# Moving the query and key norm roots to the Pool engine as a power, with the query sums, the router's row norms and the PSUM bank order rescheduled

A Trainium2 kernel in raw Bass, reviewed for correctness before it was run.

## The reference

~~~python
import numpy as np
import jax
import jax.numpy as jnp
def _softmax(x, axis=-1):
    return jax.nn.softmax(x, axis=axis)
def _gelu(x):
    return jax.nn.gelu(x, approximate=True)
def _silu(x):
    return jax.nn.silu(x)
def _sigmoid(x):
    return jax.nn.sigmoid(x)
def _layernorm(x, axis=-1, eps=1e-05):
    m = jnp.mean(x, axis=axis, keepdims=True)
    v = jnp.var(x, axis=axis, keepdims=True)
    return (x - m) / jnp.sqrt(v + eps)
def _scatter_add(tgt, idx, src, axis=0):
    return tgt.at[idx].add(src)
def _segment_sum(src, seg, n):
    return jax.ops.segment_sum(src, seg, n)
kernel_name = 'mk_seq_preln_d1_jaxref_r8_2951e1'
def setup_inputs(seed: int=0):
    np.random.seed(seed)
    _w = jnp.asarray
    def _L0_attn_setup():
        import jax, jax.numpy as jnp
        import numpy as np
        DIM = 128
        HEADS = 16
        DIM_HEAD = 64
        SCALE = 16.0
        EPS = 1e-05
        def layernorm(x, g):
            mean = jnp.mean(x, axis=-1, keepdims=True)
            var = jnp.var(x, axis=-1, keepdims=True)
            return (x - mean) * jax.lax.rsqrt(var + EPS) * g
        def l2norm(t):
            return t / jnp.maximum(jnp.linalg.norm(t, axis=-1, keepdims=True), 1e-12)
        key = jax.random.key(seed)
        ks = jax.random.split(key, 5)
        inner = HEADS * DIM_HEAD
        x = jax.random.normal(ks[0], (2, 256, DIM), dtype=jnp.float32)
        Wq = jax.random.normal(ks[1], (inner, DIM), dtype=jnp.float32) * 0.02
        Wkv = jax.random.normal(ks[2], (2 * DIM_HEAD, DIM), dtype=jnp.float32) * 0.02
        Wout = jax.random.normal(ks[3], (DIM, inner), dtype=jnp.float32) * 0.02
        g1 = jnp.ones((DIM,), dtype=jnp.float32)
        g2 = jnp.ones((DIM,), dtype=jnp.float32)
        return {'x': x, 'g1': g1, 'Wq': Wq, 'Wkv': Wkv, 'Wout': Wout, 'g2': g2}
    _L0_attn_in = _L0_attn_setup()
    def _L0_ffn_setup():
        import jax, jax.numpy as jnp
        import numpy as np
        import math
        N_EXP = 8
        TOP_K = 2
        CAPACITY_FACTOR = 1.25
        def _capacity(num_tokens):
            cap = math.floor(TOP_K * CAPACITY_FACTOR * num_tokens / N_EXP)
            cap += cap % 2
            return int(cap)
        key = jax.random.key(seed)
        k1, k2, k3, k4 = jax.random.split(key, 4)
        B, C, d = (4, 128, 128)
        x = jax.random.normal(k1, (B, C, d), dtype=jnp.float32)
        w_g = jax.random.normal(k2, (d, N_EXP), dtype=jnp.float32) * 0.02
        c_fc = jax.random.normal(k3, (N_EXP, d, 4 * d), dtype=jnp.float32) * 0.02
        c_proj = jax.random.normal(k4, (N_EXP, 4 * d, d), dtype=jnp.float32) * 0.02
        return {'x': x, 'w_g': w_g, 'c_fc': c_fc, 'c_proj': c_proj}
    _L0_ffn_in = _L0_ffn_setup()
    _d = {'L0_attn_x': _L0_attn_in['x'], 'L0_attn_g1': _L0_attn_in['g1'], 'L0_attn_Wq': _L0_attn_in['Wq'], 'L0_attn_Wkv': _L0_attn_in['Wkv'], 'L0_attn_Wout': _L0_attn_in['Wout'], 'L0_attn_g2': _L0_attn_in['g2'], 'L0_ffn_w_g': _L0_ffn_in['w_g'], 'L0_ffn_c_fc': _L0_ffn_in['c_fc'], 'L0_ffn_c_proj': _L0_ffn_in['c_proj']}
    _x0 = _d['L0_attn_x']
    _d['L0_attn_x'] = jax.random.normal(jax.random.fold_in(jax.random.key(seed), 1), (8, 512, 128), dtype=_x0.dtype)
    del _x0
    return _d
def reference(L0_attn_x, L0_attn_g1, L0_attn_Wq, L0_attn_Wkv, L0_attn_Wout, L0_attn_g2, L0_ffn_w_g, L0_ffn_c_fc, L0_ffn_c_proj):
    def _L0_attn_ref(x, g1, Wq, Wkv, Wout, g2):
        import jax, jax.numpy as jnp
        import numpy as np
        DIM = 128
        HEADS = 16
        DIM_HEAD = 64
        SCALE = 16.0
        EPS = 1e-05
        def layernorm(x, g):
            mean = jnp.mean(x, axis=-1, keepdims=True)
            var = jnp.var(x, axis=-1, keepdims=True)
            return (x - mean) * jax.lax.rsqrt(var + EPS) * g
        def l2norm(t):
            return t / jnp.maximum(jnp.linalg.norm(t, axis=-1, keepdims=True), 1e-12)
        b, n, _ = x.shape
        xn = layernorm(x, g1)
        q = xn @ Wq.T
        kv = xn @ Wkv.T
        k, v = (kv[..., :DIM_HEAD], kv[..., DIM_HEAD:])
        q = q.reshape(b, n, HEADS, DIM_HEAD).transpose(0, 2, 1, 3)
        q = q * SCALE
        q, k = (l2norm(q), l2norm(k))
        srt = np.sqrt(SCALE).astype(np.float32)
        q, k = (q * srt, k * srt)
        sim = jnp.einsum('bhid,bjd->bhij', q, k)
        max_neg = -jnp.finfo(sim.dtype).max
        causal_mask = jnp.triu(jnp.ones((n, n), dtype=bool), 1)
        sim = jnp.where(causal_mask, max_neg, sim)
        attn = jax.nn.softmax(sim.astype(jnp.float32), axis=-1).astype(sim.dtype)
        out = jnp.einsum('bhij,bjd->bhid', attn, v)
        out = out.transpose(0, 2, 1, 3).reshape(b, n, HEADS * DIM_HEAD)
        out = out @ Wout.T
        return layernorm(out, g2)
    def _L0_ffn_ref(x, w_g, c_fc, c_proj):
        import jax, jax.numpy as jnp
        import numpy as np
        import math
        N_EXP = 8
        TOP_K = 2
        CAPACITY_FACTOR = 1.25
        def _capacity(num_tokens):
            cap = math.floor(TOP_K * CAPACITY_FACTOR * num_tokens / N_EXP)
            cap += cap % 2
            return int(cap)
        B, C, d = x.shape
        T = B * C
        cap = _capacity(T)
        xt = x.reshape(T, d)
        logits = xt @ w_g
        top_v, top_i = jax.lax.top_k(logits, TOP_K)
        full = jnp.full_like(logits, -jnp.inf)
        full = full.at[jnp.arange(T)[:, None], top_i].set(top_v)
        probs = jax.nn.softmax(full, axis=-1)
        exp_mask = jax.nn.one_hot(top_i, N_EXP, dtype=jnp.int32)
        exp_mask = jnp.transpose(exp_mask, (1, 0, 2))
        exp_rank = jnp.cumsum(exp_mask.reshape(TOP_K * T, N_EXP), axis=0) - 1
        exp_rank = exp_rank.reshape(TOP_K, T, N_EXP)
        exp_mask = exp_mask * (exp_rank < cap).astype(jnp.int32)
        exp_rank = jnp.sum(exp_mask * exp_rank, axis=-1)
        exp_weights = exp_mask.astype(x.dtype) * probs[None]
        rank_oh = jax.nn.one_hot(exp_rank, cap, dtype=x.dtype)
        cb_weight = jnp.einsum('kte,ktc->tec', exp_weights, rank_oh)
        sec_mask = (cb_weight != 0).astype(x.dtype)
        exp_batches = jnp.einsum('tec,td->ecd', sec_mask, xt)
        h = jax.nn.gelu(jnp.einsum('ecd,edf->ecf', exp_batches, c_fc), approximate=False)
        exp_out = jnp.einsum('ecf,efd->ecd', h, c_proj)
        out = cb_weight.reshape(T, N_EXP * cap) @ exp_out.reshape(N_EXP * cap, d)
        return out.reshape(B, C, d)
    x = L0_attn_x
    x = x + _L0_attn_ref(_layernorm(x, axis=-1), L0_attn_g1, L0_attn_Wq, L0_attn_Wkv, L0_attn_Wout, L0_attn_g2)
    x = x + _L0_ffn_ref(_layernorm(x, axis=-1), L0_ffn_w_g, L0_ffn_c_fc, L0_ffn_c_proj)
    return x
_drawn_inputs = setup_inputs
def setup_inputs(seed=0):
    import zlib
    import numpy as np
    out = dict(_drawn_inputs(seed))
    spreads = {'L0_attn_g1': (1.0, 0.2), 'L0_attn_g2': (1.0, 0.2)}
    factors = {}
    for name, (base, spread) in spreads.items():
        noise = np.random.default_rng([zlib.crc32(name.encode()), seed]).standard_normal(out[name].shape)
        drawn = base * np.exp(spread * noise) if base else spread * noise
        out[name] = jnp.asarray(drawn.astype(out[name].dtype))
    for name, factor in factors.items():
        out[name] = (out[name] * factor).astype(out[name].dtype)
    return out
~~~

## The kernel before

This version passed the check below.

Parts that the change does not touch are left out, as marked.

~~~python
from contextlib import ExitStack
import numpy as np
import concourse.bass as bass
from concourse import mybir
ALU = mybir.AluOpType
ACT = mybir.ActivationFunctionType
F32 = mybir.dt.float32
BF16 = mybir.dt.bfloat16
F32R = mybir.dt.float32r
U32 = mybir.dt.uint32
I32 = mybir.dt.int32
AX_X = mybir.AxisListType.X
P = 128
TOPK = 2
EPS = 1e-5
SCALE = 16.0
CAPACITY_FACTOR = 1.25
A_JOBS = {
    0: [[], [], ["xnT"]],
    1: [["kv"], ["q0"], ["q1"]],
    2: [["q2"], ["q3"], ["q4"]],
    3: [["q5"], ["q6"], ["q7"]],
    4: [["qT0"], ["qT1"], []],
    5: [["qT2"], ["qT3"], []],
    6: [["qT4"], ["qT5"], []],
    7: [["qT6"], ["kT"], ["qT7"]],
}
Q_SUMS = {2: [0, 1], 3: [2, 3], 4: [4, 5, 6, 7]}
Q_SCALES = {3: (0, {1: [0, 1], 2: [2, 3]}), 5: (1, {0: [0, 1], 1: [2, 3]})}
ORDER = ["oT6", "xnT", "oT7", "kv", "q0", "q1", "q2", "q3", "q4", "oT0", "q5", "q6", "oT1", "q7", "oT2", "qT0", "qT1",
         "oT3", "qT2", "qT3", "x1T", "oT4", "qT4", "qT5", "oT5", "qT6", "kT", "qT7"]
FIRST_ORDER = ["xnT", "kv"] + [f"q{j}" for j in range(8)] + [f"qT{p}" for p in range(7)] + ["kT", "qT7"]
ROOT_STEPS = 8
def build(nc, x, g1, wqT, wkvT, woT, g2, w_g, c_fc, c_proj, out):
    B, N, D = x.shape
    NT = N // P
    T = B * N
    HD = wqT.shape[1]
    DH = wkvT.shape[1] // 2
    H = HD // DH
    PAIRS = H // 2
    E = w_g.shape[1]
    F = c_fc.shape[2]
    FC = F // P
    CAP = int(TOPK * CAPACITY_FACTOR * T / E)
    CAP += CAP % 2
    CT = CAP // P
    GT = 2
    GR = CT // GT
    ROW = D + 2
    FAR = 1.0e6
    TINY_Q = (1e-12 / SCALE) ** 2
    TINY_K = 1e-24
    PADS = 16
# ... lines 55 to 59 left out
    dispatch = nc.dram_tensor("dispatch", [E * CAP, ROW], F32, kind="Internal").ap()
    combine = nc.dram_tensor("combine", [TOPK * T, D], F32, kind="Internal").ap()
# ... lines 62 to 65 left out
    with ExitStack() as ctx:
        def sb(name, shape, dt=F32):
            return ctx.enter_context(nc.sbuf_tensor(name, shape, dt))
        def ps(name, shape, dt=F32):
            return ctx.enter_context(nc.psum_tensor(name, shape, dt))
        def sem(name):
            return ctx.enter_context(nc.semaphore(name))
# ... lines 73 to 90 left out
        ln_var = sb("ln_var", [P, NT])
        ln_tmp = sb("ln_tmp", [P, NT])
        ln_rstd = sb("ln_rstd", [P, NT])
        xn = sb("xn", [P, NT, D])
        xnT_hi = sb("xnT_hi", [P, N], F32R)
        xnT_lo = sb("xnT_lo", [P, N], F32R)
        kv_sb = sb("kv_sb", [P, NT, 2 * DH])
        k_sq = sb("k_sq", [P, NT, DH])
        k_ss = sb("k_ss", [P, NT])
        k_tmp = sb("k_tmp", [P, NT])
        k_rn = sb("k_rn", [P, NT])
        k_two = sb("k_two", [P, NT, 2, DH])
        q_tok = sb("q_tok", [P, NT, HD])
        q_sq = sb("q_sq", [P, 8, N])
        q_ss = sb("q_ss", [P, NT, 8])
        q_tmp = sb("q_tmp", [P, NT, 8])
        q_rn = sb("q_rn", [P, NT, 8])
        q_unit = sb("q_unit", [P, 2, NT, 8])
        kT_hi = sb("kT_hi", [P, N], F32R)
        kT_lo = sb("kT_lo", [P, N], F32R)
        qT = sb("qT", [P, PAIRS, 2, N], F32R)
        v_one = sb("v_one", [P, NT, DH + 1])
        probs = sb("probs", [P, 2, 2, 1280])
        rsum = sb("rsum", [P, 2, NT])
        o_tok = sb("o_tok", [P, 2, NT, 2 * DH])
        oT = sb("oT", [P, PAIRS, N])
# ... lines 117 to 160 left out
        y_cols, lg_cols, rank_cols = slice(384, 384 + D), slice(384, 384 + NT * E), slice(384, 384 + (NT + 1) * TOPK * E)
        h_ps = [t[:].rearrange("p a (c n) -> p (a c) n", n=GT * P) for t in scores]
        (wq_in, wkv_in, wo_in, wg_in, g_in, init_done, x_loaded, xres_loaded,
         consts_ready, pool_const, memset_ready) = [sem(n) for n in (
            "wq_in", "wkv_in", "wo_in", "wg_in", "g_in", "init_done", "x_loaded", "xres_loaded",
            "consts_ready", "pool_const", "memset_ready")]
        (scores_ready, exp_done, masked, pv_ready, o_normed) = [sem(n) for n in (
            "scores_ready", "exp_done", "masked", "pv_ready", "o_normed")]
        (xn_ready, xnT_ps, xnT_hi_ready, xnT_ready, kv_ps, kv_out, q_ps, q_squared,
         q_summed, q_root, q_normed, k_root, k_normed, kT_ps, kT_hi_ready, kT_ready, qT_ps, qT_hi_ready, qT_ready,
         v_ready, w_hi_ready, w_split) = [sem(n) for n in (
            "xn_ready", "xnT_ps", "xnT_hi_ready", "xnT_ready", "kv_ps", "kv_out", "q_ps",
            "q_squared", "q_summed", "q_root", "q_normed", "k_root", "k_normed", "kT_ps", "kT_hi_ready", "kT_ready",
            "qT_ps", "qT_hi_ready", "qT_ready", "v_ready", "w_hi_ready", "w_split")]
        (oT_ps, oT_ready, y_ps, y_copied, y_normed, y_scaled, x1_ready, rows_ready, x1T_ps, x1T_ready, lg_ps,
         lg_ready, gap_ready, gap_exp_ready, mask_ready, rank_ps, rank_out, slots_ready, dispatched) = [sem(n) for n in (
            "oT_ps", "oT_ready", "y_ps", "y_copied", "y_normed", "y_scaled", "x1_ready", "rows_ready", "x1T_ps",
            "x1T_ready", "lg_ps", "lg_ready", "gap_ready", "gap_exp_ready", "mask_ready", "rank_ps", "rank_out",
            "slots_ready", "dispatched")]
        (ln_step, k_step, qn_step, rs_step, c_step, r_step, rank_step) = [sem(n) for n in (
            "ln_step", "k_step", "qn_step", "rs_step", "c_step", "r_step", "rank_step")]
        waits_apart = sem("waits_apart")
        w_loaded = [sem(f"w_loaded{u}") for u in range(2)]
        xt_loaded = [sem(f"xt_loaded{u}") for u in range(2)]
        (xtT_ps, xtT_ready, h_ready, gelu_done, y2_ps, y2_ready, dest_ready) = [sem(n) for n in (
            "xtT_ps", "xtT_ready", "h_ready", "gelu_done", "y2_ps", "y2_ready", "dest_ready")]
        sent = [sem(f"sent{i}") for i in range(2)]
        comb_loaded = [sem(f"comb_loaded{i}") for i in range(4)]
        (comb_sum, out_ready, stored) = [sem(n) for n in ("comb_sum", "out_ready", "stored")]
        block = ctx.enter_context(nc.Block())
        def bank(job):
            return rotating[ORDER.index(job) % 2]
        def past(n):
            return max(n, 0) if isinstance(n, int) else n
        def batches(eng, run):
# ... lines 196 to 203 left out
        W_ITERS = E // 2
        GROUPS = 2 * GR
# ... lines 206 to 213 left out
        def _(sp):
# ... lines 215 to 223 left out
            def next_x(b):
                sp.wait_ge(xn_ready, past(b))
                sp.dma_start(x_in[:], x_t[b]).then_inc(x_loaded, 16)
            next_x(1)
            with sp.Fori(2, B) as b:
                next_x(b)
                sp.wait_ge(x1_ready, past(b - 1))
                sp.dma_start(x_res[:], x_t[b - 1]).then_inc(xres_loaded, 16)
            sp.wait_ge(x1_ready, past(B - 1))
            sp.dma_start(x_res[:], x_t[B - 1]).then_inc(xres_loaded, 16)
            def expert_loads(m, first):
                for u in range(2):
                    e = m * 2 + u
                    if not first:
                        sp.wait_ge(y2_ps, past(GROUPS * (m - 1) + GR * (u + 1)))
                    sp.dma_start(fc_sb[u][:], fc_t[e]).then_inc(w_loaded[u], 16)
                    sp.dma_start(proj_sb[u][:], proj_t[e]).then_inc(w_loaded[u], 16)
                    if first and u == 0:
                        sp.wait_ge(dispatched, PADS + 128 * B)
                    if not first:
                        sp.wait_ge(y2_ready, past(GROUPS * (m - 1) + GR * (u + 1)))
                    sp.dma_start(xt[u][:], dispatch_e[e]).then_inc(xt_loaded[u], 16)
            expert_loads(0, True)
# ... lines 247 to 260 left out
        def _(pool):
            nc.gpsimd.dma_start(g1_col[:], g1.rearrange("(p o) -> p o", o=1)).then_inc(g_in, 16)
            nc.gpsimd.dma_start(g2_row[:], g2.rearrange("(o d) -> o d", o=1).broadcast_to([P, D])).then_inc(g_in, 16)
            nc.gpsimd.memset(ident[:], 0.0).then_inc(pool_const, 1)
            nc.gpsimd.memset(before[:], 1.0).then_inc(pool_const, 1)
            nc.gpsimd.memset(ones[:], 1.0).then_inc(pool_const, 1)
            nc.gpsimd.iota(e_down[:], pattern=[[0, NT], [-1, E]], base=E, channel_multiplier=0,
                           allow_small_or_imprecise_dtypes=True).then_inc(pool_const, 1)
            nc.gpsimd.iota(token_id[:], pattern=[[P, NT]], base=0, channel_multiplier=1,
                           allow_small_or_imprecise_dtypes=True).then_inc(pool_const, 1)
            pool.wait_ge(pool_const, 5)
            nc.gpsimd.affine_select(out=ident[:], in_=ident[:], compare_op=ALU.not_equal, fill=1.0, base=0,
                                    pattern=[[-1, P]], channel_multiplier=1).then_inc(consts_ready, 1)
            nc.gpsimd.affine_select(out=before[:], in_=before[:], compare_op=ALU.is_gt, fill=0.0, base=0,
                                    pattern=[[1, P]], channel_multiplier=-1).then_inc(consts_ready, 1)
            def q_scale(n, half, its):
                pool.wait_ge(q_root, 2 * n + half + 1)
                for it in its:
                    q = q_tok[:, it, half * 512:half * 512 + 512].rearrange("p (h d) -> p h d", d=DH)
                    nc.gpsimd.tensor_tensor(q, q, q_unit[:, half, it, :].unsqueeze(2).broadcast_to([P, 8, DH]),
                                            ALU.mult).then_inc(q_normed, 1)
            def causal(b, p, s):
                pool.wait_ge(exp_done, 24 * b + 3 * p + s + 1)
                pool.sem_inc(waits_apart, 1)
                for jt, i0, n, c in score_blocks(s):
                    v = probs[:, p % 2, :, 512 * s + c:512 * s + c + P]
# ... lines 287 to 289 left out
            def dispatch_rows(b, parts):
                for i in parts:
                    if i == 0:
                        pool.wait_ge(slots_ready, b + 1)
                        pool.wait_ge(dispatched, PADS + 128 * b)
                        pool.sem_inc(waits_apart, 1)
                    k, it = 1 - i // NT, i % NT
                    pool.indirect_dma_start(
                        out=dispatch, out_offset=bass.IndirectOffsetOnAxis(ap=slot_u[:, it, k:k + 1], axis=0),
                        in_=rows[:, it, k, :], in_offset=None, bounds_check=E * CAP - 1,
                        oob_is_err=False).then_inc(dispatched, 16)
            pool.wait_ge(memset_ready, 4)
            pool.dma_start(dispatch_init, pad_rows[:].rearrange("p q r -> p (q r)").unsqueeze(1).broadcast_to(
                [P, dispatch_init.shape[1], 4 * ROW])).then_inc(dispatched, 16)
            for half in range(2):
                q_scale(0, half, range(NT))
            def run(b, has_rows, has_next):
                for p in range(PAIRS):
                    for s in range(3):
                        causal(b, p, s)
                        if has_next and p in Q_SCALES and s in Q_SCALES[p][1]:
                            q_scale(b + 1, Q_SCALES[p][0], Q_SCALES[p][1][s])
                        if has_rows and 3 * p + s < TOPK * NT:
                            dispatch_rows(b - 2, [3 * p + s])
            run(0, False, True)
            run(1, False, True)
            with pool.Fori(2, B - 1) as b:
                run(b, True, True)
            run(B - 1, True, False)
            dispatch_rows(B - 2, range(TOPK * NT))
            dispatch_rows(B - 1, range(TOPK * NT))
            pool.wait_ge(init_done, 16)
            def groups(m):
                for u in range(2):
                    pool.wait_ge(dest_ready, 2 * m + u + 1)
                    pool.sem_inc(waits_apart, 1)
                    for r in range(GR):
                        k = GR * u + r
                        pool.wait_ge(y2_ready, GROUPS * m + k + 1)
                        pool.sem_inc(waits_apart, 1)
                        for i in range(GT):
                            t = GT * r + i
# ... lines 332 to 336 left out
            for i in range(2):
                pool.wait_ge(sent[i], 16 * GT * W_ITERS * GR)
        @block.scalar
        def _(act):
            def q_copy(n, j):
                half, it = divmod(j, NT)
                act.wait_ge(q_ps, 8 * n + j + 1)
                act.wait_ge(qT_ps, past(8 * n))
                act.wait_ge(q_summed, past(8 * n))
                src = bank(f"q{j}")
                nc.scalar.copy(q_tok[:, it, half * 512:half * 512 + 512], src[:])
                nc.scalar.activation(q_sq[:, j, :], src[:], ACT.Square).then_inc(q_squared, 1)
            def qT_copy(n, p):
                act.wait_ge(qT_ps, 8 * n + p + 1)
                src = bank(f"qT{p}")
                nc.scalar.copy(qT[0:DH, p, 0, :], src[0:DH, :])
                nc.scalar.copy(qT[DH:P, p, 1, :], src[DH:P, :]).then_inc(qT_hi_ready, 1)
            def oT_copy(b, p):
                act.wait_ge(oT_ps, 8 * b + p + 1)
                if p == 0:
                    act.wait_ge(y_ps, past(NT * b))
                nc.scalar.copy(oT[:, p, :], bank(f"oT{p}")[:]).then_inc(oT_ready, 1)
            def jobs(n, p, place):
# ... lines 360 to 410 left out
        def _(pe):
# ... lines 412 to 494 left out
            def o_transposes(b, p, free):
                pe.wait_ge(o_normed, 16 * b + 2 * p + 2)
                pe.wait_ge(*free)
                transposes_in(lambda it: o_tok[:, p % 2, it, :], bank(f"oT{p}")).then_inc(oT_ps, 1)
            def out_projection(b, it):
# ... lines 500 to 503 left out
                last.then_inc(y_ps, 1)
            def x1_transposes(b, free):
                pe.wait_ge(rows_ready, b + 1)
                pe.wait_ge(*free)
                transposes_in(lambda it: rows[:, it, 0, 0:D], bank("x1T")).then_inc(x1T_ps, 1)
            def router(b):
                pe.wait_ge(x1T_ready, b + 1)
# ... lines 511 to 531 left out
            def run(b, has_prev, has_next):
                for p in range(PAIRS):
                    pb, pp = (b, p - 1) if p >= 1 else (b - 1, 7)
                    has_values = p >= 1 or has_prev
                    def jobs(place):
                        if has_next and p in A_JOBS:
                            for job in A_JOBS[p][place]:
                                a_job(b + 1, job, bank_user(job, b, has_prev, has_next))
                    def free(job):
                        return bank_user(job, b, has_prev, has_next)
                    scores_step(b, p, 0)
                    if p < 2 and has_prev:
                        o_transposes(b - 1, p + 6, free(f"oT{p + 6}"))
                    if p == 6 and has_prev:
                        x1_transposes(b - 1, free("x1T"))
                    if p >= 4:
                        o_transposes(b, p - 2, free(f"oT{p - 2}"))
                    scores_step(b, p, 1)
                    if has_values:
                        project = has_prev and p in (2, 3)
                        values(pb, pp, 0, (lambda: out_projection(b - 1, 2 * p - 3)) if project else None)
                    if p == 3:
                        o_transposes(b, 0, free("oT0"))
                    jobs(0)
                    scores_step(b, p, 2)
                    jobs(1)
                    if has_values:
                        extra = None
                        if has_prev:
                            extra = {1: lambda: out_projection(b - 1, 0), 2: lambda: out_projection(b - 1, 2),
                                     6: lambda: router(b - 1), 7: lambda: ranks(b - 1)}.get(p)
                        values(pb, pp, 1, extra)
                    if p == 3:
# ... lines 565 to 583 left out
            def transposes(m, k):
                u, r = divmod(k, GR)
                if r == 0:
                    pe.wait_ge(xt_loaded[u], 16 * (m + 1))
                pe.wait_ge(xtT_ready, past(GROUPS * m + k - 1))
                for i in range(GT):
                    last = nc.tensor.transpose(banks[k % 2][:, i * P:i * P + P], xt[u][:, GT * r + i, 0:D], ident[:])
                last.then_inc(xtT_ps, 1)
            def up(m, k):
# ... lines 593 to 596 left out
                pe.wait_ge(xtT_ready, g + 1)
                pe.wait_ge(gelu_done, past(g - 1))
                for c in range(FC):
                    last = nc.tensor.matmul(h_ps[k % 2][:, c, :], fc_sb[u][:, c * P:c * P + P], xtT[:, k % 2, :],
# ... lines 601 to 631 left out
        def _(dve):
            v = nc.vector
            def inverse_root(x, y, t, step, at):
                v.tensor_scalar(y.bitcast(I32), x.bitcast(I32), -0.5, 1597463007.0, ALU.mult, ALU.add).then_inc(step, 1)
                dve.wait_ge(step, at + 1)
                v.tensor_tensor(t, x, y, ALU.mult).then_inc(step, 1)
                dve.wait_ge(step, at + 2)
                v.tensor_tensor(t, t, y, ALU.mult).then_inc(step, 1)
                dve.wait_ge(step, at + 3)
                v.scalar_tensor_tensor(out=t, in0=t, scalar=-10.0 / 3.0, in1=t, op0=ALU.add, op1=ALU.mult).then_inc(step, 1)
                dve.wait_ge(step, at + 4)
                v.scalar_tensor_tensor(out=y, in0=t, scalar=5.0, in1=y, op0=ALU.add, op1=ALU.mult).then_inc(step, 1)
                dve.wait_ge(step, at + 5)
                v.tensor_tensor(t, x, y, ALU.mult).then_inc(step, 1)
                dve.wait_ge(step, at + 6)
                v.scalar_tensor_tensor(out=t, in0=t, scalar=-27.0 / 1024.0, in1=y, op0=ALU.mult,
                                       op1=ALU.mult).then_inc(step, 1)
                dve.wait_ge(step, at + 7)
                v.scalar_tensor_tensor(out=y, in0=t, scalar=0.5625, in1=y, op0=ALU.add, op1=ALU.mult).then_inc(step, 1)
                dve.wait_ge(step, at + ROOT_STEPS)
            MOMENT_STEPS = 3 + ROOT_STEPS
            def moments(src, stats, mv, var, rstd, tmp, step, at, gain=1.0, guard=EPS):
# ... lines 654 to 661 left out
                dve.wait_ge(step, at + 2)
                v.tensor_scalar(var[:], mv[:, :, 1], gain, guard, ALU.mult, ALU.add).then_inc(step, 1)
                dve.wait_ge(step, at + 3)
                inverse_root(var[:], rstd[:], tmp[:], step, at + 3)
            def normalise(src, dst, mv, rstd, done):
                for it in range(NT):
                    last = v.tensor_scalar(dst(it), src[:, it, :], mv[:, it, 0:1], rstd[:, it:it + 1],
                                           ALU.subtract, ALU.mult)
                last.then_inc(done, 1)
            def input_norms(n):
                dve.wait_ge(x_loaded, 16 * (n + 1))
                dve.wait_ge(xnT_ps, past(n))
                moments(x_in, ln_stats, ln_mv, ln_var, ln_rstd, ln_tmp, ln_step, MOMENT_STEPS * n, 1.0 + EPS, EPS * EPS)
                normalise(x_in, lambda it: xn[:, it, :], ln_mv, ln_rstd, xn_ready)
            K_STEPS = 3 + ROOT_STEPS
            def a_job(n, job):
                if job == "xnT":
                    dve.wait_ge(xnT_ps, n + 1)
                    dve.wait_ge(q_ps, past(8 * n))
                    v.tensor_scalar(xnT_hi[:], bank(job)[:], g1_col[:, 0:1], None, ALU.mult).then_inc(xnT_hi_ready, 1)
                    dve.wait_ge(xnT_hi_ready, n + 1)
                    v.scalar_tensor_tensor(out=xnT_lo[:], in0=bank(job)[:], scalar=g1_col[:, 0:1],
                                           in1=xnT_hi[:].bitcast(F32), op0=ALU.mult,
                                           op1=ALU.subtract).then_inc(xnT_ready, 1)
                elif job == "kv":
                    dve.wait_ge(kv_ps, n + 1)
                    dve.wait_ge(kT_ps, past(n))
                    v.tensor_copy(kv_sb[:].rearrange("p t d -> p (t d)"), bank(job)[:]).then_inc(kv_out, 1)
                elif job == "kT":
                    dve.wait_ge(kT_ps, n + 1)
                    dve.wait_ge(scores_ready, past(24 * n))
                    v.tensor_copy(kT_hi[:], bank(job)[:]).then_inc(kT_hi_ready, 1)
                    dve.wait_ge(kT_hi_ready, n + 1)
                    v.tensor_tensor(kT_lo[:], bank(job)[:], kT_hi[:].bitcast(F32), ALU.subtract).then_inc(kT_ready, 1)
                elif job.startswith("qT"):
                    p = int(job[2:])
                    dve.wait_ge(qT_hi_ready, 8 * n + p + 1)
                    v.tensor_tensor(qT[DH:P, p, 0, :], bank(job)[0:DH, :], qT[0:DH, p, 0, :].bitcast(F32), ALU.subtract)
                    v.tensor_tensor(qT[0:DH, p, 1, :], bank(job)[DH:P, :], qT[DH:P, p, 1, :].bitcast(F32),
                                    ALU.subtract).then_inc(qT_ready, 1)
            def keys_norm(n):
                dve.wait_ge(kv_out, n + 1)
                v.tensor_tensor(k_sq[:], kv_sb[:, :, 0:DH], kv_sb[:, :, 0:DH], ALU.mult).then_inc(k_step, 1)
                dve.wait_ge(k_step, K_STEPS * n + 1)
                v.tensor_reduce(k_ss[:], k_sq[:], AX_X, ALU.add).then_inc(k_step, 1)
                dve.wait_ge(k_step, K_STEPS * n + 2)
                v.tensor_scalar(k_ss[:], k_ss[:], TINY_K, None, ALU.max).then_inc(k_step, 1)
                dve.wait_ge(k_step, K_STEPS * n + 3)
                inverse_root(k_ss[:], k_rn[:], k_tmp[:], k_step, K_STEPS * n + 3)
                for a in range(2):
                    last = v.tensor_tensor(k_two[:, :, a, :], kv_sb[:, :, 0:DH],
                                           k_rn[:].unsqueeze(2).broadcast_to([P, NT, DH]), ALU.mult)
                last.then_inc(k_normed, 1)
            Q_STEPS = 1 + ROOT_STEPS
            def q_sums(n, js):
                for j in js:
                    dve.wait_ge(q_squared, 8 * n + j + 1)
                    v.tensor_reduce(q_ss[:, j % NT, :], q_sq[:, j, :].rearrange("p (h d) -> p h d", d=DH),
                                    AX_X, ALU.add).then_inc(q_summed, 1)
                if js and js[-1] % NT == NT - 1:
                    half = js[-1] // NT
                    at = Q_STEPS * (2 * n + half)
                    dve.wait_ge(q_summed, 8 * n + NT * (half + 1))
                    v.tensor_scalar(q_ss[:], q_ss[:], TINY_Q, None, ALU.max).then_inc(qn_step, 1)
                    dve.wait_ge(qn_step, at + 1)
                    flat = [a[:].rearrange("p t h -> p (t h)") for a in (q_ss, q_rn, q_tmp)]
                    inverse_root(*flat, qn_step, at + 1)
                    dve.wait_ge(q_normed, past(8 * n - 4 + NT * half))
                    v.tensor_copy(q_unit[:, half], q_rn[:]).then_inc(q_root, 1)
            def values_in(b):
                dve.wait_ge(pv_ready, past(16 * b))
                v.tensor_copy(v_one[:, :, 0:DH], kv_sb[:, :, DH:2 * DH]).then_inc(v_ready, 1)
            def o_norm(b, p, head):
                h = 16 * b + 2 * p + head
                dve.wait_ge(pv_ready, h + 1)
                dve.wait_ge(oT_ps, past(8 * b + p - 1))
                v.reciprocal(rsum[:, head, :].unsqueeze(2), pv_v[head][:, :, DH:DH + 1]).then_inc(rs_step, 1)
                dve.wait_ge(rs_step, h + 1)
                v.tensor_tensor(o_tok[:, p % 2, :, head * DH:head * DH + DH], pv_v[head][:, :, 0:DH],
                                rsum[:, head, :].unsqueeze(2).broadcast_to([P, NT, DH]), ALU.mult).then_inc(o_normed, 1)
            def y_copy(b, it):
                dve.wait_ge(y_ps, NT * b + it + 1)
                v.tensor_copy(y_tok[:, it, :], pv[(it + 1) % 2][:, y_cols]).then_inc(y_copied, 1)
            C_STEPS = 2 * MOMENT_STEPS
# ... lines 746 to 748 left out
            def x1_from_y(b):
# ... lines 750 to 752 left out
                v.tensor_tensor(yn[:], yn[:], g2_row[:].unsqueeze(1).broadcast_to([P, NT, D]),
                                ALU.mult).then_inc(y_scaled, 1)
                dve.wait_ge(y_scaled, b + 1)
                v.tensor_tensor(yn[:], yn[:], x_res[:], ALU.add).then_inc(x1_ready, 1)
            def x1_moments(b):
                dve.wait_ge(x1_ready, b + 1)
                moments(yn, c_stats, c_mv, c_var, c_rstd, c_tmp, c_step, C_STEPS * b + MOMENT_STEPS)
            def x1_norms(b):
                dve.wait_ge(dispatched, PADS + 128 * b)
                normalise(yn, lambda it: rows[:, it, 0, 0:D], c_mv, c_rstd, rows_ready)
                v.tensor_copy(x1_all[:, bass.ds(b * NT, NT), :], yn[:])
                dve.wait_ge(rows_ready, b + 1)
                v.tensor_copy(rows[:, :, 1, 0:D], rows[:, :, 0, 0:D])
            def x1T_copy(b):
                dve.wait_ge(x1T_ps, b + 1)
                v.tensor_copy(x1T[:], bank("x1T")[:]).then_inc(x1T_ready, 1)
            def logits_out(b):
                dve.wait_ge(lg_ps, b + 1)
                v.tensor_copy(logits[:].rearrange("p t e -> p (t e)"), pv[1][:, lg_cols]).then_inc(lg_ready, 1)
            def choose(b):
                at = 12 * b
                dve.wait_ge(lg_ready, b + 1)
                for k in range(TOPK):
                    src = logits if k == 0 else lg_rest
                    v.tensor_reduce(top[:, k, :], src[:], AX_X, ALU.max).then_inc(r_step, 1)
                    dve.wait_ge(r_step, at + 6 * k + 1)
                    v.tensor_tensor(eq[:], src[:], top[:, k, :].unsqueeze(2).broadcast_to([P, NT, E]),
# ... lines 780 to 814 left out
            def slots(b):
                at = 8 * b
                v.tensor_scalar(token_id[:], token_id[:], float(N), None, ALU.add)
                v.tensor_tensor(rank[:].rearrange("p t k e -> p t (k e)"), rank[:].rearrange("p t k e -> p t (k e)"),
                                mask[:].rearrange("p t k e -> p t (k e)"), ALU.mult).then_inc(rank_step, 1)
                dve.wait_ge(rank_step, at + 2)
                dve.wait_ge(rank_out, b + 2)
                v.tensor_tensor(first_sel[:], mask[:, :, 1, :],
                                count[:, 0, :].unsqueeze(1).broadcast_to([P, NT, E]), ALU.mult).then_inc(rank_step, 1)
                dve.wait_ge(rank_step, at + 3)
                v.tensor_reduce(rank_sel[:].rearrange("p t k -> p (t k)"), rank[:].rearrange("p t k e -> p (t k) e"),
                                AX_X, ALU.add)
                v.tensor_reduce(first_cnt[:], first_sel[:], AX_X, ALU.add).then_inc(rank_step, 1)
                dve.wait_ge(rank_step, at + 4)
                v.tensor_scalar(over[:, :, 0], rank_sel[:, :, 0], float(CAP), FAR, ALU.is_ge, ALU.mult)
                v.tensor_tensor(place[:, :, 1], rank_sel[:, :, 1], first_cnt[:], ALU.add).then_inc(rank_step, 1)
                dve.wait_ge(rank_step, at + 5)
                v.tensor_scalar(over[:, :, 1], place[:, :, 1], float(CAP), FAR, ALU.is_ge, ALU.mult)
                v.scalar_tensor_tensor(out=slot_f[:, :, 0], in0=pick[:, 0, :], scalar=-float(CAP),
                                       in1=rank_sel[:, :, 0], op0=ALU.mult, op1=ALU.add)
                v.scalar_tensor_tensor(out=slot_f[:, :, 1], in0=pick[:, 1, :], scalar=-float(CAP),
                                       in1=rank_sel[:, :, 1], op0=ALU.mult, op1=ALU.subtract).then_inc(rank_step, 1)
                dve.wait_ge(rank_step, at + 6)
                v.tensor_scalar(slot_f[:, :, 0], slot_f[:, :, 0], float(E * CAP), None, ALU.add)
                v.tensor_scalar(slot_f[:, :, 1], slot_f[:, :, 1], float(E * CAP + CAP - 1), None, ALU.add).then_inc(rank_step, 1)
                dve.wait_ge(rank_step, at + 7)
                v.tensor_tensor(slot_f[:], slot_f[:], over[:], ALU.add).then_inc(rank_step, 1)
                dve.wait_ge(rank_step, at + 8)
                v.tensor_copy(slot_u[:], slot_f[:]).then_inc(slots_ready, 1)
            v.memset(zero_rows[:], 0.0).then_inc(memset_ready, 1)
            v.memset(pad_rows[:, :, 0:D + 1], 0.0).then_inc(memset_ready, 1)
            v.memset(pad_rows[:, :, D + 1:ROW], FAR).then_inc(memset_ready, 1)
            v.memset(count[:], 0.0).then_inc(rank_out, 1)
            v.memset(v_one[:, :, DH:DH + 1], 1.0).then_inc(memset_ready, 1)
            dve.wait_ge(memset_ready, 4)
            dve.wait_ge(rank_out, 1)
# ... lines 851 to 854 left out
            v.tensor_copy(wkv_hi[:], wkv_in_sb).then_inc(w_hi_ready, 1)
            dve.wait_ge(w_hi_ready, 1)
            v.tensor_tensor(wkv_lo[:], wkv_in_sb, wkv_hi[:].bitcast(F32), ALU.subtract).then_inc(w_split, 1)
            dve.wait_ge(wq_in, 16)
            v.tensor_copy(wq_hi[:], wq_in_sb).then_inc(w_hi_ready, 1)
            dve.wait_ge(w_hi_ready, 2)
            v.tensor_tensor(wq_lo[:], wq_in_sb, wq_hi[:].bitcast(F32), ALU.subtract).then_inc(w_split, 1)
            a_job(0, "xnT")
            a_job(0, "kv")
            keys_norm(0)
            q_sums(0, [0, 1, 2, 3])
            q_sums(0, [4, 5, 6, 7])
            for job in FIRST_ORDER[10:]:
                a_job(0, job)
            def run(b, has_prev, has_next):
                for p in range(PAIRS):
                    pb, pp = (b, p - 1) if p >= 1 else (b - 1, 7)
                    has_values = p >= 1 or has_prev
                    def jobs(place):
                        if has_next and p in A_JOBS:
                            for job in A_JOBS[p][place]:
                                a_job(b + 1, job)
                    if p == 0 and has_next:
                        input_norms(b + 1)
                    if has_prev and p == 6:
                        x1T_copy(b - 1)
                    if has_prev and p in (2, 3):
                        dve.wait_ge(pv_ready, 16 * pb + 2 * pp + 1)
                        y_copy(b - 1, 2 * p - 3)
                    if has_values:
                        o_norm(pb, pp, 0)
                    jobs(0)
                    if has_prev and p == 4:
                        x1_from_y(b - 1)
                    if has_prev and p == 5:
                        x1_moments(b - 1)
                    if has_next:
                        q_sums(b + 1, Q_SUMS.get(p, []))
                    jobs(1)
                    if has_prev and p in (1, 2, 6, 7):
                        dve.wait_ge(pv_ready, 16 * pb + 2 * pp + 2)
                    if has_prev and p in (1, 2):
                        y_copy(b - 1, 2 * p - 2)
                    if has_prev and p == 6:
                        logits_out(b - 1)
                    if has_prev and p == 7:
                        ranks_out(b - 1)
                    if has_values:
                        o_norm(pb, pp, 1)
                    if p == 0:
                        values_in(b)
                    if p == 1 and has_next:
                        keys_norm(b + 1)
                    if has_prev and p == 3:
                        y_moments(b - 1)
                    if has_prev and p == 5:
                        x1_norms(b - 1)
                    if has_prev and p == 6:
                        choose(b - 1)
                    jobs(2)
                    if has_prev and p == 7:
                        slots(b - 1)
            batches(dve, run)
            b = B - 1
            o_norm(b, 7, 0)
            o_norm(b, 7, 1)
# ... lines 921 to 932 left out
            def xtT_copy(m, k):
                g = GROUPS * m + k
                u, r = divmod(k, GR)
                if r == 0:
                    dve.wait_ge(xt_loaded[u], 16 * (m + 1))
                    if not (isinstance(m, int) and m == 0):
                        for i in range(2):
                            dve.wait_ge(sent[i], past(16 * GT * (GR * (m - 1) + (GR * (u + 1) + 1 - i) // 2)))
                    v.tensor_copy(dest_u[u][:], xt[u][:, :, D + 1]).then_inc(dest_ready, 1)
                dve.wait_ge(xtT_ps, g + 1)
                dve.wait_ge(h_ready, past(g - 1))
                v.tensor_copy(xtT[:, k % 2, :], banks[k % 2][:, 0:GT * P]).then_inc(xtT_ready, 1)
            def weigh(m, k):
# ... lines 946 to 978 left out
def kernel(L0_attn_x, L0_attn_g1, L0_attn_Wq, L0_attn_Wkv, L0_attn_Wout, L0_attn_g2, L0_ffn_w_g, L0_ffn_c_fc,
# ... lines 980 to 994 left out
    args = [nc.dram_tensor(n, a.shape, mybir.dt.from_np(a.dtype), kind="ExternalInput").ap() for n, a in arrays.items()]
    out = nc.dram_tensor("out", arrays["x"].shape, F32, kind="ExternalOutput").ap()
# ... lines 997 to 1000 left out
~~~

## The change

The change takes the inverse square roots of the query and key norms off the Vector engine. Vector now sums and guards the squares. Pool raises them to the power -0.5 against a constant tile, and also scales the keys. `q_ss` gets one half per group of 8 heads, so the sums spread over pairs 2 to 5. The router's `x1_norms` and transposes move later within the batch, with `ORDER` adjusted to the new PE issue order, so that Vector work is more even and fewer engines stall.

~~~diff
--- before.py
+++ after.py
@@ -24,12 +24,12 @@
     5: [["qT2"], ["qT3"], []],
     6: [["qT4"], ["qT5"], []],
     7: [["qT6"], ["kT"], ["qT7"]],
 }
-Q_SUMS = {2: [0, 1], 3: [2, 3], 4: [4, 5, 6, 7]}
-Q_SCALES = {3: (0, {1: [0, 1], 2: [2, 3]}), 5: (1, {0: [0, 1], 1: [2, 3]})}
+Q_SUMS = {2: [0, 1, 2], 3: [3, 4], 4: [5, 6], 5: [7]}
+Q_SCALES = {3: (0, {1: [0, 1], 2: [2, 3]}), 5: (1, {1: [0, 1], 2: [2, 3]})}
 ORDER = ["oT6", "xnT", "oT7", "kv", "q0", "q1", "q2", "q3", "q4", "oT0", "q5", "q6", "oT1", "q7", "oT2", "qT0", "qT1",
-         "oT3", "qT2", "qT3", "x1T", "oT4", "qT4", "qT5", "oT5", "qT6", "kT", "qT7"]
+         "oT3", "qT2", "qT3", "oT4", "x1T", "qT4", "qT5", "oT5", "qT6", "kT", "qT7"]
 FIRST_ORDER = ["xnT", "kv"] + [f"q{j}" for j in range(8)] + [f"qT{p}" for p in range(7)] + ["kT", "qT7"]
 ROOT_STEPS = 8
 def build(nc, x, g1, wqT, wkvT, woT, g2, w_g, c_fc, c_proj, out):
     B, N, D = x.shape
@@ -96,16 +96,14 @@
         xnT_lo = sb("xnT_lo", [P, N], F32R)
         kv_sb = sb("kv_sb", [P, NT, 2 * DH])
         k_sq = sb("k_sq", [P, NT, DH])
         k_ss = sb("k_ss", [P, NT])
-        k_tmp = sb("k_tmp", [P, NT])
         k_rn = sb("k_rn", [P, NT])
         k_two = sb("k_two", [P, NT, 2, DH])
         q_tok = sb("q_tok", [P, NT, HD])
         q_sq = sb("q_sq", [P, 8, N])
-        q_ss = sb("q_ss", [P, NT, 8])
-        q_tmp = sb("q_tmp", [P, NT, 8])
-        q_rn = sb("q_rn", [P, NT, 8])
+        q_ss = sb("q_ss", [P, 2, NT, 8])
+        minus_half = sb("minus_half", [P, NT, 8])
         q_unit = sb("q_unit", [P, 2, NT, 8])
         kT_hi = sb("kT_hi", [P, N], F32R)
         kT_lo = sb("kT_lo", [P, N], F32R)
         qT = sb("qT", [P, PAIRS, 2, N], F32R)
@@ -166,20 +164,21 @@
             "consts_ready", "pool_const", "memset_ready")]
         (scores_ready, exp_done, masked, pv_ready, o_normed) = [sem(n) for n in (
             "scores_ready", "exp_done", "masked", "pv_ready", "o_normed")]
         (xn_ready, xnT_ps, xnT_hi_ready, xnT_ready, kv_ps, kv_out, q_ps, q_squared,
-         q_summed, q_root, q_normed, k_root, k_normed, kT_ps, kT_hi_ready, kT_ready, qT_ps, qT_hi_ready, qT_ready,
+         q_summed, q_guarded, q_root, q_normed, k_guarded, k_root, k_normed, kT_ps, kT_hi_ready, kT_ready, qT_ps, qT_hi_ready, qT_ready,
          v_ready, w_hi_ready, w_split) = [sem(n) for n in (
             "xn_ready", "xnT_ps", "xnT_hi_ready", "xnT_ready", "kv_ps", "kv_out", "q_ps",
-            "q_squared", "q_summed", "q_root", "q_normed", "k_root", "k_normed", "kT_ps", "kT_hi_ready", "kT_ready",
+            "q_squared", "q_summed", "q_guarded", "q_root", "q_normed", "k_guarded", "k_root", "k_normed", "kT_ps",
+            "kT_hi_ready", "kT_ready",
             "qT_ps", "qT_hi_ready", "qT_ready", "v_ready", "w_hi_ready", "w_split")]
         (oT_ps, oT_ready, y_ps, y_copied, y_normed, y_scaled, x1_ready, rows_ready, x1T_ps, x1T_ready, lg_ps,
          lg_ready, gap_ready, gap_exp_ready, mask_ready, rank_ps, rank_out, slots_ready, dispatched) = [sem(n) for n in (
             "oT_ps", "oT_ready", "y_ps", "y_copied", "y_normed", "y_scaled", "x1_ready", "rows_ready", "x1T_ps",
             "x1T_ready", "lg_ps", "lg_ready", "gap_ready", "gap_exp_ready", "mask_ready", "rank_ps", "rank_out",
             "slots_ready", "dispatched")]
-        (ln_step, k_step, qn_step, rs_step, c_step, r_step, rank_step) = [sem(n) for n in (
-            "ln_step", "k_step", "qn_step", "rs_step", "c_step", "r_step", "rank_step")]
+        (ln_step, k_step, rs_step, c_step, r_step, rank_step) = [sem(n) for n in (
+            "ln_step", "k_step", "rs_step", "c_step", "r_step", "rank_step")]
         waits_apart = sem("waits_apart")
         w_loaded = [sem(f"w_loaded{u}") for u in range(2)]
         xt_loaded = [sem(f"xt_loaded{u}") for u in range(2)]
         (xtT_ps, xtT_ready, h_ready, gelu_done, y2_ps, y2_ready, dest_ready) = [sem(n) for n in (
@@ -267,13 +266,25 @@
             nc.gpsimd.iota(e_down[:], pattern=[[0, NT], [-1, E]], base=E, channel_multiplier=0,
                            allow_small_or_imprecise_dtypes=True).then_inc(pool_const, 1)
             nc.gpsimd.iota(token_id[:], pattern=[[P, NT]], base=0, channel_multiplier=1,
                            allow_small_or_imprecise_dtypes=True).then_inc(pool_const, 1)
-            pool.wait_ge(pool_const, 5)
+            nc.gpsimd.memset(minus_half[:], -0.5).then_inc(pool_const, 1)
+            pool.wait_ge(pool_const, 6)
             nc.gpsimd.affine_select(out=ident[:], in_=ident[:], compare_op=ALU.not_equal, fill=1.0, base=0,
                                     pattern=[[-1, P]], channel_multiplier=1).then_inc(consts_ready, 1)
             nc.gpsimd.affine_select(out=before[:], in_=before[:], compare_op=ALU.is_gt, fill=0.0, base=0,
                                     pattern=[[1, P]], channel_multiplier=-1).then_inc(consts_ready, 1)
+            def q_roots(n, half):
+                pool.wait_ge(q_guarded, 2 * n + half + 1)
+                nc.gpsimd.tensor_tensor(q_unit[:, half], q_ss[:, half], minus_half[:], ALU.pow).then_inc(q_root, 1)
+            def keys_norm(n):
+                pool.wait_ge(k_guarded, n + 1)
+                nc.gpsimd.tensor_tensor(k_rn[:], k_ss[:], minus_half[:, :, 0], ALU.pow).then_inc(k_root, 1)
+                pool.wait_ge(k_root, n + 1)
+                for a in range(2):
+                    last = nc.gpsimd.tensor_tensor(k_two[:, :, a, :], kv_sb[:, :, 0:DH],
+                                                   k_rn[:].unsqueeze(2).broadcast_to([P, NT, DH]), ALU.mult)
+                last.then_inc(k_normed, 1)
             def q_scale(n, half, its):
                 pool.wait_ge(q_root, 2 * n + half + 1)
                 for it in its:
                     q = q_tok[:, it, half * 512:half * 512 + 512].rearrange("p (h d) -> p h d", d=DH)
@@ -300,14 +311,20 @@
                         oob_is_err=False).then_inc(dispatched, 16)
             pool.wait_ge(memset_ready, 4)
             pool.dma_start(dispatch_init, pad_rows[:].rearrange("p q r -> p (q r)").unsqueeze(1).broadcast_to(
                 [P, dispatch_init.shape[1], 4 * ROW])).then_inc(dispatched, 16)
+            keys_norm(0)
             for half in range(2):
+                q_roots(0, half)
                 q_scale(0, half, range(NT))
             def run(b, has_rows, has_next):
                 for p in range(PAIRS):
                     for s in range(3):
                         causal(b, p, s)
+                        if has_next and p == 2 and s == 2:
+                            keys_norm(b + 1)
+                        if has_next and p in Q_SCALES and s == 0:
+                            q_roots(b + 1, Q_SCALES[p][0])
                         if has_next and p in Q_SCALES and s in Q_SCALES[p][1]:
                             q_scale(b + 1, Q_SCALES[p][0], Q_SCALES[p][1][s])
                         if has_rows and 3 * p + s < TOPK * NT:
                             dispatch_rows(b - 2, [3 * p + s])
@@ -541,18 +558,18 @@
                         return bank_user(job, b, has_prev, has_next)
                     scores_step(b, p, 0)
                     if p < 2 and has_prev:
                         o_transposes(b - 1, p + 6, free(f"oT{p + 6}"))
-                    if p == 6 and has_prev:
-                        x1_transposes(b - 1, free("x1T"))
                     if p >= 4:
                         o_transposes(b, p - 2, free(f"oT{p - 2}"))
                     scores_step(b, p, 1)
                     if has_values:
                         project = has_prev and p in (2, 3)
                         values(pb, pp, 0, (lambda: out_projection(b - 1, 2 * p - 3)) if project else None)
                     if p == 3:
                         o_transposes(b, 0, free("oT0"))
+                    if p == 6 and has_prev:
+                        x1_transposes(b - 1, free("x1T"))
                     jobs(0)
                     scores_step(b, p, 2)
                     jobs(1)
                     if has_values:
@@ -672,9 +689,8 @@
                 dve.wait_ge(x_loaded, 16 * (n + 1))
                 dve.wait_ge(xnT_ps, past(n))
                 moments(x_in, ln_stats, ln_mv, ln_var, ln_rstd, ln_tmp, ln_step, MOMENT_STEPS * n, 1.0 + EPS, EPS * EPS)
                 normalise(x_in, lambda it: xn[:, it, :], ln_mv, ln_rstd, xn_ready)
-            K_STEPS = 3 + ROOT_STEPS
             def a_job(n, job):
                 if job == "xnT":
                     dve.wait_ge(xnT_ps, n + 1)
                     dve.wait_ge(q_ps, past(8 * n))
@@ -698,37 +714,26 @@
                     dve.wait_ge(qT_hi_ready, 8 * n + p + 1)
                     v.tensor_tensor(qT[DH:P, p, 0, :], bank(job)[0:DH, :], qT[0:DH, p, 0, :].bitcast(F32), ALU.subtract)
                     v.tensor_tensor(qT[0:DH, p, 1, :], bank(job)[DH:P, :], qT[DH:P, p, 1, :].bitcast(F32),
                                     ALU.subtract).then_inc(qT_ready, 1)
-            def keys_norm(n):
+            def key_sums(n):
                 dve.wait_ge(kv_out, n + 1)
                 v.tensor_tensor(k_sq[:], kv_sb[:, :, 0:DH], kv_sb[:, :, 0:DH], ALU.mult).then_inc(k_step, 1)
-                dve.wait_ge(k_step, K_STEPS * n + 1)
+                dve.wait_ge(k_step, 2 * n + 1)
                 v.tensor_reduce(k_ss[:], k_sq[:], AX_X, ALU.add).then_inc(k_step, 1)
-                dve.wait_ge(k_step, K_STEPS * n + 2)
-                v.tensor_scalar(k_ss[:], k_ss[:], TINY_K, None, ALU.max).then_inc(k_step, 1)
-                dve.wait_ge(k_step, K_STEPS * n + 3)
-                inverse_root(k_ss[:], k_rn[:], k_tmp[:], k_step, K_STEPS * n + 3)
-                for a in range(2):
-                    last = v.tensor_tensor(k_two[:, :, a, :], kv_sb[:, :, 0:DH],
-                                           k_rn[:].unsqueeze(2).broadcast_to([P, NT, DH]), ALU.mult)
-                last.then_inc(k_normed, 1)
-            Q_STEPS = 1 + ROOT_STEPS
+                dve.wait_ge(k_step, 2 * n + 2)
+                v.tensor_scalar(k_ss[:], k_ss[:], TINY_K, None, ALU.max).then_inc(k_guarded, 1)
             def q_sums(n, js):
                 for j in js:
+                    half, it = divmod(j, NT)
                     dve.wait_ge(q_squared, 8 * n + j + 1)
-                    v.tensor_reduce(q_ss[:, j % NT, :], q_sq[:, j, :].rearrange("p (h d) -> p h d", d=DH),
+                    if it == 0:
+                        dve.wait_ge(q_root, past(2 * n + half - 1))
+                    v.tensor_reduce(q_ss[:, half, it, :], q_sq[:, j, :].rearrange("p (h d) -> p h d", d=DH),
                                     AX_X, ALU.add).then_inc(q_summed, 1)
-                if js and js[-1] % NT == NT - 1:
-                    half = js[-1] // NT
-                    at = Q_STEPS * (2 * n + half)
-                    dve.wait_ge(q_summed, 8 * n + NT * (half + 1))
-                    v.tensor_scalar(q_ss[:], q_ss[:], TINY_Q, None, ALU.max).then_inc(qn_step, 1)
-                    dve.wait_ge(qn_step, at + 1)
-                    flat = [a[:].rearrange("p t h -> p (t h)") for a in (q_ss, q_rn, q_tmp)]
-                    inverse_root(*flat, qn_step, at + 1)
-                    dve.wait_ge(q_normed, past(8 * n - 4 + NT * half))
-                    v.tensor_copy(q_unit[:, half], q_rn[:]).then_inc(q_root, 1)
+                    if it == NT - 1:
+                        dve.wait_ge(q_summed, 8 * n + j + 1)
+                        v.tensor_scalar(q_ss[:, half], q_ss[:, half], TINY_Q, None, ALU.max).then_inc(q_guarded, 1)
             def values_in(b):
                 dve.wait_ge(pv_ready, past(16 * b))
                 v.tensor_copy(v_one[:, :, 0:DH], kv_sb[:, :, DH:2 * DH]).then_inc(v_ready, 1)
             def o_norm(b, p, head):
@@ -860,9 +865,9 @@
             dve.wait_ge(w_hi_ready, 2)
             v.tensor_tensor(wq_lo[:], wq_in_sb, wq_hi[:].bitcast(F32), ALU.subtract).then_inc(w_split, 1)
             a_job(0, "xnT")
             a_job(0, "kv")
-            keys_norm(0)
+            key_sums(0)
             q_sums(0, [0, 1, 2, 3])
             q_sums(0, [4, 5, 6, 7])
             for job in FIRST_ORDER[10:]:
                 a_job(0, job)
@@ -876,21 +881,21 @@
                                 a_job(b + 1, job)
                     if p == 0 and has_next:
                         input_norms(b + 1)
                     if has_prev and p == 6:
-                        x1T_copy(b - 1)
+                        x1_norms(b - 1)
                     if has_prev and p in (2, 3):
                         dve.wait_ge(pv_ready, 16 * pb + 2 * pp + 1)
                         y_copy(b - 1, 2 * p - 3)
                     if has_values:
                         o_norm(pb, pp, 0)
+                    if has_prev and p == 6:
+                        x1T_copy(b - 1)
                     jobs(0)
+                    if has_next:
+                        q_sums(b + 1, Q_SUMS.get(p, []))
                     if has_prev and p == 4:
                         x1_from_y(b - 1)
-                    if has_prev and p == 5:
-                        x1_moments(b - 1)
-                    if has_next:
-                        q_sums(b + 1, Q_SUMS.get(p, []))
                     jobs(1)
                     if has_prev and p in (1, 2, 6, 7):
                         dve.wait_ge(pv_ready, 16 * pb + 2 * pp + 2)
                     if has_prev and p in (1, 2):
@@ -903,13 +908,13 @@
                         o_norm(pb, pp, 1)
                     if p == 0:
                         values_in(b)
                     if p == 1 and has_next:
-                        keys_norm(b + 1)
+                        key_sums(b + 1)
                     if has_prev and p == 3:
                         y_moments(b - 1)
                     if has_prev and p == 5:
-                        x1_norms(b - 1)
+                        x1_moments(b - 1)
                     if has_prev and p == 6:
                         choose(b - 1)
                     jobs(2)
                     if has_prev and p == 7:
~~~

## The check

The check is the build for the chip, then a run in the instruction-level simulator with its race detector on. The run must end, and the outputs must be finite and agree with the reference within bounds. The ways it can end:

A. it passes
B. a data race: two accesses to the same memory (SBUF, PSUM or DRAM) that nothing orders, a PSUM bank conflict among them
C. a semaphore race: a wait that different increments can meet, or an increment or clear that is not ordered with a wait and can change what the wait sees
D. deadlock or hang: instructions wait on each other for ever, whether the build finds the cycle, the simulator stops, or the run times out
E. NaN or inf turns up in an output or on the way
F. wrong values: finite, but they differ from the reference by more than the check allows
G. a read of memory that was never written or still holds another tile's data, or an access out of bounds
H. the build refuses the kernel: no space, an operand or instruction that the hardware rules do not allow, or a check of the builder such as low-precision accumulation
I. the chip stops the program with an error

## The review, before the run

**Query path.**
- `q_ss[:, half]` is written by DVE and read by Pool's pow, which increments `q_root`.
- Before reuse, DVE runs `dve.wait_ge(q_root, past(2 * n + half - 1))`. The root of (n-1, half) is increment 2(n-1)+half+1 = 2n+half-1, so the count is exact. At n=0 `past` clips it to 0.
- The guard waits `q_summed` at 8n+j+1. The new `Q_SUMS` still visits 0 to 7 in order, so the counts hold.
- `q_guarded` reaches 2n+half+1, the value Pool waits for.
- Pool reads `q_unit` after `pool.wait_ge(q_root, 2 * n + half + 1)`, so it does not rely on Pool program order.
- Rewriting `q_unit` no longer waits on `q_normed` directly. ACT's `q_copy` waits `qT_ps` at 8n, and those transposes consume the scaled queries. `q_squared` and `q_guarded` carry that order to Pool.

**Key path.**
- DVE increments `k_step` twice per batch, and the waits at 2n+1 and 2n+2 match.
- Pool waits `k_guarded`, writes `k_rn`, waits `k_root`, then writes `k_two`. The increment on the second multiply covers the first, since each Pool core works in order.
- `kv_sb`, `k_ss` and `k_two` are reused only after `dve.wait_ge(kT_ps, past(n))`. The kT transposes follow `k_normed`, so Pool's reads have ended.

**Constants and names.** `minus_half` is the sixth `pool_const` increment, and Pool waits for 6. A wait for 5 elsewhere would still cover the first five. The widened semaphore tuple matches its name list in order. `q_rn`, `q_tmp`, `k_tmp` and `qn_step` have no remaining visible users, and SBUF use falls.

**Progress of Pool.**
- At p=2, s=2 it needs `key_sums` from DVE p=1.
- At p=3, s=0 it needs the sum for j=3. DVE reaches that after `o_norm(b,2,0)`, which needs only masks that Pool finished at p=2.
- At p=5, s=0 it needs j=7. DVE first does `o_norm(b,4,0)` and qT2, which need the p=4 masks and the half-0 scales, both done.
- Half 1 is scaled by p=5, s=2, before PE's qT4 at p=6.

**Rotating banks.**
- PE at p=6 now issues oT4, x1T, qT4, qT5, the same as `ORDER`.
- oT4 has index 20 (bank 0) and follows qT2. x1T has index 21 (bank 1) and follows qT3. Both predecessors are freed by DVE at p=5.
- qT4 (22) now needs oT4 copied out by ACT. qT5 (23) needs `x1T_ready`.
- DVE runs `x1_norms` at the start of p=6, then `o_norm(b,5,0)`, then `x1T_copy`. PE runs `values(b,5,0)`, then the x1 transposes. No cycle appears.
- In the tail x1T changes bank, but its wait on `rows_ready` comes after the earlier users have been drained.

**Rows.** `x1_norms` still waits `dispatched` at PADS+128b. Pool issues the batch it needs by p=2, s=1 of the same trip. `choose` and `slots` still come after it. `c_mv` and `yn` are not rewritten before p=6.

**Numerics.** The guards 1e-24 and about 3.9e-27 are normal fp32 numbers, and their inverse roots are finite. The old `inverse_root` also converges to x^-0.5 (8/3 × 0.375 = 1), so no factor is lost. The pow operand shapes agree: [P, NT, 8] for queries and [P, NT] for keys.

**Least trusted.** First is `ALU.pow` in a GpSimd `tensor_tensor`, which the builder must accept. Giving the exponent as a full tensor suggests that form was chosen on purpose. Second is ACT's hidden order at p=6. If `qT_copy(4)` preceded `oT_copy(4)`, qT4's new bank predecessor would deadlock. PE's order makes the opposite the natural mirror.

Chances: A 78%, B 4%, C 2%, D 6%, E 1%, F 2%, G 1%, H 5%, I 1%.

Forecast: A.

## The result

The version passed the check.

## Which parts matter

Each of these was run through the same check:

- the change without its part at lines 276 to 310 (from `def q_scale(n, half, its):`) of the kernel before: deadlocked ("DeadlockException: Deadlock detected! / simulate(): machine quiescent with 45 timeline(s) still parked — deadlock: /   core 0 I-1053: parked on SemWait { wait: SyncWait { sync_type: semaphore, id: 134, ant_name: Some("qT_ps"), wait_mode: sem_ge_imm, wait_value: Some(1), wait_reg: None }, receive_overhead_ns: 8 }")

## Why

The pass and one run with a part left out are the evidence. The rest is reading of the printed lines.

**The new Pool code carries the chain.** DVE no longer increments `q_root` or `k_normed`, and `k_root` had no visible increment before; the only visible producers of the three are now Pool's `q_roots` and `keys_norm`. Without the part at lines 276 to 310, which holds both functions and all their calls, the simulator ended quiescent with a wait for `qT_ps` at 1 parked.

In code order, Pool's first `q_scale(0, 0, ...)` then stops at `pool.wait_ge(q_root, 2 * n + half + 1)`, value 1, which nothing supplies. No scaled queries follow, so the first query transposes do not finish. The parked value fits `act.wait_ge(qT_ps, 8 * n + p + 1)` with n = 0 and p = 0. PE's own wait is in lines left out. In the full change `q_roots` precedes `q_scale` in the prologue and in `run`. Swapping the two in the prologue would put Pool behind its own later increment (not run).

**The guard follows the new grouping.** `Q_SUMS` now gives `[3, 4]` to pair 3. The old test `if js and js[-1] % NT == NT - 1:` would see 4 and skip the guard of half 0. The new `if it == NT - 1:` sits inside the loop and fires at j = 3 and j = 7. Keeping the old test would have left `q_guarded` short and Pool waiting (not run).

**`q_ss` has one half per root.** The sum of j = 4 now follows the guard of j = 3 on DVE with no wait for Pool's pow of half 0. With the old `[P, NT, 8]` tile, j = 4 would overwrite slot 0 while Pool could be reading it: a data race (not run). With `[P, 2, NT, 8]` the two touch different bytes.

Across batches, `dve.wait_ge(q_root, past(2 * n + half - 1))` names the root of (n-1, half), since that is increment 2(n-1)+half+1. If PE's query transposes, whose waits are left out, wait for `q_normed`, a second order runs through `act.wait_ge(qT_ps, past(8 * n))` and `q_squared`, so dropping the explicit wait might go unnoticed. No run tells.

**Dropping the direct wait on `q_normed`.** Both the reading and the rewriting of `q_unit` are now on Pool. The same chain through `qT_ps`, `q_squared` and `q_guarded` also stands behind the rewrite.

**Key buffers.** `key_sums` raises `k_guarded` once per batch, and Pool waits for n+1. `kv_sb` is refilled only after `dve.wait_ge(kT_ps, past(n))`, and a new `k_guarded` follows that refill. For the new Pool code this closes `kv_sb`, `k_ss` and `k_two`, provided PE's kT transposes wait for `k_normed`, which is left out.

**Progress at pair 6.** PE runs oT4, `values(b, 5, 0)`, then x1T. DVE runs `x1_norms`, `o_norm(b, 5, 0)`, then `x1T_copy`. DVE writes the rows before it takes up `o_norm(b, 5, 0)`, so PE's wait for `rows_ready` can be met, and of PE's work before x1T the copy needs nothing that PE issues after x1T.

**Not settled.** No run isolates the swap of x1T and oT4 in `ORDER`, the new `Q_SCALES`, or the wait on `q_root`. `bank_user` and ACT's job order are left out, so for them only the pass speaks.

## On a chip

The pass shows that the builder and the simulator accept `ALU.pow` in a GpSimd `tensor_tensor` and that the outputs computed through it are within bounds; nothing shown says how accurate or how fast it is on trn2. The new Pool chain through `k_rn` and `q_unit` stays within each partition and waits on `k_root` and `q_root`, which meets the warning in the Trainium skill's GPSIMD Engine Reference that consecutive Pool instructions do not synchronise the cores. A chip run remains open (not run).

## The review in hindsight

The forecast was right. What decided it was counting `q_root` as 2n+half+1 per root and matching it to both the Pool wait and the DVE reuse wait, then walking Pool's stops at pairs 2, 3 and 5 against what DVE still had to do.

The review also saw that removing the direct `q_normed` wait leaves an order through `qT_ps`, `q_squared` and `q_guarded`.

Its weakest step was "PE's order makes the opposite the natural mirror", an inference about ACT lines that are left out. The pass shows no deadlock there, but the printed code could not close it. Acceptance of `ALU.pow` was likewise inferred from the form of the exponent, and the pass settled it.

One thing went unsaid: the review noted that `Q_SUMS` still visits 0 to 7 in order, but not that the group `[3, 4]` crosses the half boundary. That is why the guard test had to move into the loop. The half index of `q_ss` answers something else: Pool may still be reading half 0 when DVE goes on to j = 4.

## What to carry to other kernels

When a producer moves to another engine, list each semaphore the old code raised and find its new increment, placed ahead of every wait on that same engine that needs it; here, leaving out the new Pool code deadlocked the kernel. When work is regrouped, recheck any test on the last item of a group and any buffer that two groups now touch closer together. When a direct wait is dropped, write down the remaining chain of waits that stands in for it.
